# A change to a kernel

A Trainium2 kernel in raw Bass. Each change is traced through the code before it is run; then its result is given, and at the end why.

## The inputs

From the reference program:

~~~python
kernel_name = 'mk_decoder_postln_d1_seqx_r2_85cf12'
~~~

The reference program's inputs, by name, type and shape:

~~~text
x: float32 [8, 512, 512]
ctx_1024: float32 [8, 512, 512]
L0_attn_w_attn: float32 [1024, 512]
L0_attn_b_attn: float32 [1024]
L0_attn_w_k2: float32 [512, 512]
L0_attn_b_k2: float32 [512]
L0_attn_w_proj: float32 [512, 512]
L0_attn_b_proj: float32 [512]
L0_xattn_Wv: float32 [32, 32]
L0_xattn_Wk: float32 [32, 32]
L0_xattn_Wq: float32 [32, 32]
L0_xattn_Wo: float32 [512, 512]
L0_xattn_bo: float32 [512]
L0_ffn_gate_w: float32 [512, 8]
L0_ffn_w0: float32 [512, 512]
L0_ffn_b0: float32 [512]
L0_ffn_w1: float32 [512, 512]
L0_ffn_b1: float32 [512]
~~~

## The kernel

This version passes the check below. Parts that the changes do not touch are left out, as marked.

~~~python
import math
from contextlib import ExitStack
import numpy as np
import concourse.bass as bass
from concourse import mybir
F32 = mybir.dt.float32
F32R = mybir.dt.float32r
BF16 = mybir.dt.bfloat16
ALU = mybir.AluOpType
ACT = mybir.ActivationFunctionType
AX = mybir.AxisListType.X
BATCH, SEQ, DIM, HEADS, EXPERTS = 8, 512, 512, 16, 8
P = 128
HEAD_DIM = DIM // HEADS
TILES = SEQ // P
GROUPS = DIM // P
PER = P // HEAD_DIM
NG = BATCH * GROUPS
SLOTS = TILES * PER
NS = NG * SLOTS
# ... lines 21 to 34 left out
def rows_of(j):
    return slice(HEAD_DIM * j, HEAD_DIM * j + HEAD_DIM)
# ... lines 37 to 54 left out
        self.bank = [ctx.enter_context(nc.psum_tensor(f"bank{i}", [P, 512], F32)) for i in range(8)]
        self.ident = sb("ident", [P, P])
# ... lines 57 to 62 left out
def constants(pool, sh):
    last = sh.future[:, SEQ - P:SEQ]
    pool.memset(sh.ident[:, :], 0.0).then_inc(sh.const, 1)
# ... lines 66 to 78 left out
class Norm:
# ... lines 80 to 84 left out
    def statistics(self, dve, b, k, r):
        if k == 0 and b > 0:
            dve.wait_ge(self.root, 4 * b + 1)
        dve.bn_stats(self.stats[:, k, :], r).then_inc(self.vec, 1)
        dve.wait_ge(self.vec, 8 * b + 2 * k + 1)
        dve.bn_aggr(self.mv[:, k, :], self.stats[:, k, :]).then_inc(self.vec, 1)
    def factors(self, pool, b):
# ... lines 92 to 94 left out
        pool.tensor_scalar(self.rstd[:, :], self.mv[:, :, 1], EPS, None, ALU.add).then_inc(self.root, 1)
# ... lines 96 to 98 left out
        pool.tensor_tensor(self.shift[:, :], self.mv[:, :, 0], self.rstd[:, :], ALU.mult).then_inc(self.root, 1)
        pool.wait_ge(self.root, 4 * b + 4)
        pool.tensor_scalar(self.shift[:, :], self.shift[:, :], -1.0, None, ALU.mult).then_inc(self.root, 1)
# ... lines 102 to 106 left out
class TileNorm:
# ... lines 108 to 112 left out
    def statistics(self, dve, b, k, r):
        t = TILES * b + k
        if b > 0:
            dve.wait_ge(self.root, 4 * (t - TILES) + 5)
        dve.bn_stats(self.stats[:, k, :], r).then_inc(self.vec, 1)
        dve.wait_ge(self.vec, 2 * t + 1)
        dve.bn_aggr(self.mv[:, k, :], self.stats[:, k, :]).then_inc(self.vec, 1)
    def factors(self, pool, b, k):
# ... lines 121 to 124 left out
        pool.tensor_scalar(self.rstd[:, ks], self.mv[:, ks, 1], EPS, None, ALU.add).then_inc(self.root, 1)
# ... lines 126 to 128 left out
        pool.tensor_tensor(self.shift[:, ks], self.mv[:, ks, 0], self.rstd[:, ks], ALU.mult).then_inc(self.root, 1)
        pool.wait_ge(self.root, 4 * t + 4)
        pool.tensor_scalar(self.shift[:, ks], self.shift[:, ks], -1.0, None, ALU.mult).then_inc(self.root, 1)
# ... lines 132 to 139 left out
class SelfPhase:
    def __init__(self, nc, ctx, t):
# ... lines 142 to 155 left out
        self.pt = [sb(f"pt{i}", [P, PER, SEQ]) for i in range(3)]
# ... lines 157 to 160 left out
        self.added = sb("self_added", [P, PER, SEQ])
        self.y_raw = sb("self_y_raw", [P, SEQ])
# ... lines 163 to 165 left out
        self.kq_landed = [[sem(f"qk_landed{r}_{j}") for j in range(PER)] for r in range(3)]
# ... lines 167 to 182 left out
        self.dve_q, self.dve_norm = sem("dve_q"), sem("dve_self_norm")
WEIGHTS = (Q, K, K2)
LANDED = (16 * GROUPS, 16 * (GROUPS + 2), 16 * 2 * GROUPS)
NORM = TILES + 1
SELF_SLOTS = range(-3 * SLOTS, NS + SLOTS)
ROUND_AT = {NS - 2: -1, NS: 0, NS + 7: 1, NS + 12: 2}
# ... lines 189 to 194 stand in the diff
def self_tensor(pe, s, second, third, cw, sh):
    pe.wait_ge(sh.const, CONSTS)
    pe.wait_ge(s.pool_ones, 3)
    for n in SELF_SLOTS:
        g, kt, j = split_slot(n)
        if n in ROUND_AT:
            memory_round_tensor(pe, s, second, third, cw, sh, ROUND_AT[n])
        if 0 <= n < NS:
# ... lines 203 to 212 left out
        if 0 <= m < NS:
# ... lines 214 to 217 left out
        if (kt, j) in PROJECTED:
# ... lines 219 to 221 left out
        if kt == 0 and j == 3 and 0 <= g - 1 < NG:
# ... lines 223 to 228 left out
            if d + 4 > NG:
                pe.wait_ge(s.dve_sh, min(d + 2, NG))
                pe.wait_ge(s.dve_norm, NORM * d)
            for jj in range(PER):
                done = pe.matmul(sh.bank[6][rows_of(jj), :], sh.ones[:, :], s.added[:, jj, :],
                                 start=True, stop=True, skip_group_check=True)
            done.then_inc(s.pe_tot, 1)
        if kt == 2 and j == 2 and 0 <= g + 1 < NG:
# ... lines 237 to 239 left out
                pe.wait_ge(s.act_k2, 2 * NG - 1)
            elif g > LATE_NORM:
                pe.wait_ge(s.dve_sh, g + 1)
            elif g >= 1:
                pe.wait_ge(s.dve_norm, NORM * g)
# ... lines 245 to 250 stand in the diff
    kq, bank = s.kq[g % 3], sh.bank[SELF_MAX[m % 3]]
    keys = P * (qt + 1)
    if qt == 0:
        pe.wait_ge(s.kq_landed[g % 3][j], 48 * (g // 3 + 1))
    if m >= 3:
# ... lines 256 to 258 left out
def self_weighted(pe, s, sh, step):
    g, kt = divmod(step, TILES)
    first, pt = kt * P, s.pt[step % 3]
# ... lines 262 to 266 left out
    for j in range(PER):
        done = pe.matmul(sh.bank[4][rows_of(j), first:SEQ], s.v[g % 2][:, kt, rows_of(j)], pt[:, j, 0:SEQ - first],
                         start=(kt == 0), stop=(kt == TILES - 1), skip_group_check=True)
    done.then_inc(s.pe_pv, 1)
def self_project(pe, s, sh, g, i):
    b, h = divmod(g, GROUPS)
    which, c = divmod(i, GROUPS)
    bank = sh.bank[6 if which == K else 7]
# ... lines 275 to 297 left out
def self_scalar(act, s, second, third, cw, sh):
# ... lines 299 to 304 left out
    for n in SELF_SLOTS:
        g, kt, j = split_slot(n)
# ... lines 307 to 312 left out
        if 0 <= n < NS:
# ... lines 314 to 316 left out
            if j == 0 and step >= 3:
                before = step - 3
                act.wait_ge(s.pe_pv, before + 1)
                act.wait_ge(s.pool_add, 3 * (before // TILES) + max(before % TILES, 1))
                if before % TILES == 0:
                    act.wait_ge(s.act_copied, before // TILES + 1)
# ... lines 323 to 337 left out
        if kt == 1 and j == 0 and 0 <= g - 1 < NG:
            act.wait_ge(s.pe_pv, TILES * g)
            if g >= 2:
                act.wait_ge(s.dve_norm, NORM * (g - 1))
            act.activation(s.y_raw[:, :], sh.bank[4][:, :], ACT.Copy).then_inc(s.act_raw, 1)
# ... lines 343 to 347 left out
        if kt == 2 and j == 1 and 0 <= g < NG:
# ... lines 349 to 351 left out
            act.activation(s.added[:, :, 0:P], s.pt[TILES * g % 3][:, :, 0:P], ACT.Copy).then_inc(s.act_copied, 1)
# ... lines 353 to 359 left out
        if kt == 3 and j == 1 and 0 <= g + 3 < NG:
            d = g + 3
            if d >= 2:
                for jj in range(PER):
                    act.wait_ge(s.kq_landed[(d - 2) % 3][jj], 48 * ((d - 2) // 3 + 1))
# ... lines 365 to 387 left out
def self_weight_low(dve, s, i):
    c, cols, raw = self_weight(s, i)
    dve.wait_ge(s.act_w, i + 1)
    dve.tensor_tensor(s.w_lo[:, c, cols], raw, s.w_hi[:, c, cols].bitcast(F32), ALU.subtract).then_inc(s.dve_w, 1)
# ... lines 392 to 394 left out
def self_vector(dve, s, second, third, cw, sh):
    dve.wait_ge(sh.const, CONSTS)
    for c in range(GROUPS):
        dve.wait_ge(s.act_xt, c + 1)
        dve.tensor_tensor(s.xt_lo[0][:, c, :], s.raw[c][:, :], s.xt_hi[0][:, c, :].bitcast(F32),
                          ALU.subtract).then_inc(s.dve_xt, 1)
# ... lines 401 to 403 left out
    dve.tensor_scalar(s.bias[:, K2 * GROUPS:], s.bias[:, K2 * GROUPS:], KSCALE, None, ALU.mult).then_inc(s.dve_bias, 1)
# ... lines 405 to 409 left out
    for n in SELF_SLOTS:
        g, kt, j = split_slot(n)
# ... lines 412 to 427 left out
        if kt == 0 and j == 2 and 0 <= g + 2 < NG:
# ... lines 429 to 431 left out
            dve.scalar_tensor_tensor(out=st[:, 3, :].bitcast(F32R), in0=sh.bank[6][:, :], scalar=bias_column(s, K, d),
                                     in1=st[:, 2, :], op0=ALU.add, op1=ALU.subtract).then_inc(s.dve_k, 1)
        if 0 <= g - 1 < NG and not LATE_NORM <= g < NG - 1:
            self_norm(dve, s, sh, g - 1, PER * kt + j - PER)
        if kt == 2 and j == 3 and 0 <= g + 1 < NG:
# ... lines 437 to 439 left out
            dve.tensor_tensor(hl[:, 1, :].bitcast(F32R), shift_bank(sh, d)[0:PER * TILES, 0:P], hl[:, 0, :],
                              ALU.subtract).then_inc(s.dve_sh, 1)
        if LATE_NORM <= g < NG - 1:
            self_norm(dve, s, sh, g - 1, PER * kt + j - 11)
        if kt == 3 and j == 2 and 0 <= g + 3 < NG:
# ... lines 445 to 447 left out
            dve.scalar_tensor_tensor(out=st[:, 1, :].bitcast(F32R), in0=sh.bank[7][:, :], scalar=bias_column(s, Q, d),
                                     in1=st[:, 0, :], op0=ALU.add, op1=ALU.subtract).then_inc(s.dve_q, 1)
            if d >= 1:
                dve.wait_ge(s.memory_stored, 16 * d)
            dve.scalar_tensor_tensor(out=s.memory[:, 0, :], in0=sh.bank[7][:, :], scalar=bias_column(s, Q, d),
                                     in1=s.relu[:, :], op0=ALU.add, op1=ALU.subtract).then_inc(s.dve_q, 1)
    arrive(dve, sh.self_done)
def self_norm(dve, s, sh, d, k):
    if 0 <= k < TILES:
        sums = sh.bank[6][:, tile_of(k)]
        dve.wait_ge(s.pe_tot, d + 1)
        dve.reciprocal(sums, sums).then_inc(s.dve_norm, 1)
    if k == TILES:
        dve.wait_ge(s.dve_norm, NORM * d + TILES)
# ... lines 462 to 464 left out
        dve.tensor_tensor(s.y_ar[d % 2][:, :], sh.bank[6][:, :], s.y_raw[:, :], ALU.mult).then_inc(s.dve_norm, 1)
def self_x_low(pool, s, x):
    if GROUPS <= x < NG:
        b, c = divmod(x, GROUPS)
        pool.wait_ge(s.act_xt, x + 1)
        pool.tensor_tensor(s.xt_lo[b % 2][:, c, :], s.raw[c][:, :], s.xt_hi[b % 2][:, c, :].bitcast(F32),
                           ALU.subtract).then_inc(s.pool_xt, 1)
def self_gpsimd(pool, s, second, cw, sh):
# ... lines 473 to 477 left out
    for step in range(NG * TILES):
        g, kt = divmod(step, TILES)
        pt = s.pt[step % 3]
# ... lines 481 to 501 left out
        pool.tensor_tensor(out, old, pt[:, :, 0:SEQ - first], ALU.add).then_inc(s.pool_add, 1)
# ... lines 503 to 505 left out
def self_sync(sp, s, second, third, cw, sh):
# ... lines 507 to 509 left out
    for i in range(3 * GROUPS):
# ... lines 511 to 514 left out
        sp.dma_start(s.pt[i // GROUPS][:, c, :], src).then_inc(s.w_landed[i // GROUPS % 2], 16)
# ... lines 516 to 520 left out
    for n in SELF_SLOTS:
        g, kt, j = split_slot(n)
# ... lines 523 to 558 left out
        if kt == 3 and j == 3 and 0 <= g - 1 < NG:
            d = g - 1
            sp.wait_ge(s.dve_norm, NORM * d + NORM)
# ... lines 562 to 567 left out
    sp.wait_ge(s.pe_mx, NS)
# ... lines 569 to 573 left out
def load_stack(sp, tile, stage, landed, heads=range(PER)):
    for j in heads:
        for band, operands in enumerate(BANDS):
            sp.dma_start(tile[rows_of(band), :, j, :].bitcast(F32), stage[rows_of(j), operands, :]).then_inc(landed[j], 16)
# ... lines 578 to 593 left out
class MemoryPhase:
    def __init__(self, nc, sb, ctx, t, first):
# ... lines 596 to 621 left out
        self.y_hi, self.y_lo = [even[0], odd[0]], [even[1], odd[1]]
# ... lines 623 to 628 left out
        self.pe_ms, self.pe_p, self.pe_pv = sem("pe_ms"), sem("pe_m_state"), sem("pe_m_pv")
        self.pe_yt, self.pe_kt, self.act_kt, self.dve_e = sem("pe_yt"), sem("pe_ka_t"), sem("act_ka_t"), sem("dve_e")
        self.dve_s, self.act_y = sem("dve_m_state"), sem("act_y_hi")
        self.act_ms, self.dve_ms, self.pool_mask = sem("act_ms"), sem("dve_ms"), sem("pool_m_mask")
        self.pool_s, self.dve_y = sem("pool_m_state"), sem("dve_y")
        self.pe_po, self.dve_po, self.pool_x = sem("pe_m_proj"), sem("dve_m_proj"), sem("pool_m_x")
# ... lines 635 to 641 stand in the diff
MEMORY_CONSTS, MEMORY_CONST_PARTS = 10, 6
EARLY_MAX = (19, 21, 22, 23, 24, 25, 27, 28, 29, 30, 31)
LAST = NG - 1
SLOTS_BEHIND = {LAST: (-16, 0), LAST + 1: (0, 2), LAST + 2: (2, 6), LAST + 3: (6, 10), LAST + 4: (10, 14),
                LAST + 5: (14, 18), LAST + 6: (18, 22), LAST + 7: (22, 25)}
CROSS_SLOTS = range(SLOTS_BEHIND[LAST + 7][1], NS + 25)
SPREAD = BATCH - 2
# ... lines 649 to 653 left out
def prepared(i, part):
    d, at = divmod(i - PREPARE, PREPARE_ROUNDS)
# ... lines 656 to 663 left out
def memory_round_tensor(pe, first, s, third, cw, sh, i):
    d = prepared(i, QUERY)
    if prepared(i - 1, QUERY) is not None:
# ... lines 667 to 669 left out
    if i in FOLDS:
        memory_fold(pe, first, s, cw, sh, 2 * FOLDS.index(i))
# ... lines 672 to 677 left out
    if d is not None:
# ... lines 679 to 700 left out
def memory_scores(pe, first, s, sh, g):
# ... lines 702 to 705 left out
    else:
        pe.wait_ge(first.dve_max, NS)
        pe.wait_ge(first.act_exp, NS)
# ... lines 709 to 736 left out
def memory_transposed(pe, first, s, sh, g):
# ... lines 738 to 740 left out
    else:
        pe.wait_ge(first.dve_max, NS)
# ... lines 743 to 753 left out
def memory_fold(pe, first, s, cw, sh, c):
    if c == 0:
        pe.wait_ge(s.fold_landed, FOLDED)
        pe.wait_ge(first.dve_norm, NORM * NG)
# ... lines 758 to 760 left out
def memory_project(pe, s, cw, sh, t):
    b, k = divmod(t, TILES)
    if k == 0:
        pe.wait_ge(s.act_y, GROUPS * (b + 1))
# ... lines 765 to 784 left out
def memory_round_scalar(act, s, third, cw, sh, i):
# ... lines 786 to 800 left out
    if 0 <= i - 1 < NG:
# ... lines 802 to 806 left out
        act.activation(s.y_hi[b % 2][:, h, :], s.y_sum[:, :], ACT.Copy).then_inc(s.act_y, 1)
# ... lines 808 to 836 left out
def memory_round_vector(dve, s, third, cw, sh, i):
    if 0 <= i < NG:
# ... lines 839 to 843 left out
        for j in (0, 1):
            dve.tensor_tensor(s.mt[i % 2][:, j, :, :], sh.bank[j][:, :].rearrange("p (c q) -> p c q", q=P),
                              s.past[:, :].unsqueeze(1).to_broadcast([P, TILES, P]), ALU.mult).then_inc(s.dve_ms, 1)
# ... lines 847 to 852 left out
        dve.tensor_tensor(s.state[i % 2][:, :, :], sh.bank[7][:, 0:P * (TILES - 1)].rearrange("p (c d) -> p c d", d=P),
                          s.own[:, :].unsqueeze(1).to_broadcast([P, TILES - 1, P]), ALU.mult).then_inc(s.dve_s, 1)
    if 0 <= i - 1 < NG:
        g = i - 1
        dve.wait_ge(s.pe_pv, g + 1)
        if g >= 1:
            dve.wait_ge(s.act_y, g)
            dve.wait_ge(s.dve_y, 2 * g)
        dve.tensor_tensor(s.y_sum[:, :], sh.bank[4][:, :], s.y_ar[g % 3][:, ZERO + 1:], ALU.add).then_inc(s.dve_y, 1)
    if 0 <= i + 1 < NG:
# ... lines 863 to 869 left out
        dve.tensor_tensor(s.e[g % 2][:, :, :], s.x[b % 3][:, :, tile_of(h)],
                          sh.bank[5][:, :].rearrange("p (k d) -> p k d", d=P), ALU.subtract).then_inc(s.dve_e, 1)
    if 0 <= i - 1 < NG:
        g = i - 1
        b, h = divmod(g, GROUPS)
        dve.wait_ge(s.act_y, g + 1)
        dve.tensor_tensor(s.y_lo[b % 2][:, h, :], s.y_sum[:, :], s.y_hi[b % 2][:, h, :].bitcast(F32),
                          ALU.subtract).then_inc(s.dve_y, 1)
# ... lines 878 to 899 left out
def memory_small_weights(dve, s, cw):
# ... lines 901 to 903 left out
    dve.tensor_tensor(cw.gate_lo[:, :, :], cw.gate_raw[:, :, :], cw.gate_hi[:, :, :].bitcast(F32),
                      ALU.subtract).then_inc(cw.dve_small, 1)
    dve.tensor_copy(cw.rows[:, :, :], s.rows_raw[:, :, :]).then_inc(cw.dve_small, 1)
    dve.wait_ge(cw.dve_small, 3)
    dve.tensor_tensor(cw.rows[32:33, :, :], s.rows_raw[32:33, :, :], cw.rows[32:33, :, :].bitcast(F32),
                      ALU.subtract).then_inc(cw.dve_small, 1)
def memory_constants(pool, s, cw, part):
# ... lines 911 to 924 left out
    if part == 5:
        for j in range(PER):
            pool.wait_ge(s.pool_const, 6 + j)
            pool.memset(s.own[rows_of(j), rows_of(j)], SCALE_MEMORY).then_inc(s.pool_const, 1)
        pool.wait_ge(s.pool_const, MEMORY_CONSTS)
def memory_gpsimd(pool, s, third, cw, sh):
    for i in MEMORY_ROUNDS:
        if 0 <= i < NG:
# ... lines 933 to 939 left out
            for c in (1, 2):
                if c == 2:
                    pool.wait_ge(s.pool_s, 2 * i + 1)
                pool.tensor_tensor(state[:, c, :], state[:, c, :], state[:, c - 1, :], ALU.add).then_inc(s.pool_s, 1)
        if i == 3:
            pool.wait_ge(s.fold_landed, FOLDED)
            pool.tensor_scalar(s.bproj[:, :], s.bproj[:, :], 2.0, None, ALU.mult).then_inc(s.pool_const, 1)
# ... lines 947 to 949 left out
        if 0 <= t < BATCH * TILES:
# ... lines 951 to 953 left out
            pool.tensor_tensor(x, x, s.bproj[:, :], ALU.add).then_inc(s.pool_x, 1)
# ... lines 955 to 969 left out
def memory_prelude_sync(sp, first, s, cw, at):
# ... lines 971 to 987 left out
    if 3 <= at < 9:
        i, half = 2 - (at - 3) // 2, (at - 3) % 2
        for j in (2 * half, 2 * half + 1):
            sp.dma_start(s.fold[rows_of(j), i, rows_of(j)], t[("wq", "wk", "wv")[i]]).then_inc(s.fold_landed, 16)
# ... lines 992 to 1051 left out
class CrossPhase:
    def __init__(self, nc, ctx, t, first, second, weights_end):
# ... lines 1054 to 1064 left out
        self.ln2, self.ln3 = TileNorm(nc, sb, sem, "ln2"), TileNorm(nc, sb, sem, "ln3")
        sb = Place(nc, STACKS, second.even)
        self.added = sb("cross_added", [P, PER, SEQ])
        self.y_hi = sb("cy_hi", [P, GROUPS, SEQ], F32R)
# ... lines 1069 to 1073 left out
        self.y_lo = y_low
        self.tanh = [sb(f"tanh{i}", [P, DIM]) for i in range(2)]
# ... lines 1076 to 1082 left out
        self.pt = [sb(f"cpt{i}", [P, PER, SEQ]) for i in range(3)]
        self.v = [sb(f"cv{i}", [P, TILES, P]) for i in range(2)]
        self.y_raw = [sb("cross_y_raw0", [P, SEQ]), y_raw1]
# ... lines 1086 to 1091 left out
        self.x3 = Place(nc, ATTENTION + LAST_FREE * STACK_BYTES, TOP)("x3", [P, TILES, DIM])
# ... lines 1093 to 1097 left out
        self.act_wo, self.act_y, self.pool_y = sem("act_wo"), sem("act_cy"), sem("pool_cy")
# ... lines 1099 to 1106 left out
        self.dve_norm = sem("dve_cross_norm")
        self.pe_po, self.pe_x2t, self.pe_gate, self.pe_lt = sem("pe_po"), sem("pe_x2t"), sem("pe_gate"), sem("pe_logits")
        self.pe_ex, self.dve_po, self.dve_x2t, self.act_x2t = sem("pe_ex"), sem("dve_po"), sem("dve_x2t"), sem("act_x2t")
        self.act_lt, self.act_gate, self.pool_x2 = sem("act_lt"), sem("act_gate"), sem("pool_x2")
        self.act_tanh, self.dve_u, self.act_w = sem("act_tanh"), sem("dve_u"), sem("act_w")
        self.dve_gate, self.act_exp_hi, self.pool_exp_lo = sem("dve_gate"), sem("act_experts"), sem("pool_experts")
        self.weight_landed = first.w_landed
LAST_BATCH = BATCH - 1
def behind(n):
    b, r = divmod(n, BATCH_SLOTS)
    return [(bb, r + more) for bb, more in ((b - 1, 0), (b - 2, BATCH_SLOTS)) if 0 <= bb < LAST_BATCH]
# ... lines 1118 to 1124 left out
UNITS, UNIT_SLOTS = 2 * TILES, 3
GATE_FIRST, GATE_OPS = 9, 15
SPLIT_EXPERT = tuple(range(29, 29 + 10 * 2 * GROUPS, 10))
Y_HIGH, Y_LOW = (36, 48, 60, 74), (37, 51, 66, 75)
def y_part(n, slots):
    for c, slot in enumerate(slots):
        b, r = divmod(n - slot, BATCH_SLOTS)
        if r == 0 and 0 <= b < BATCH:
            return GROUPS * b + c
# ... lines 1134 to 1142 stand in the diff
    return sh.bank[CROSS_MAX_FIRST[m % 3] if m < THREE_BANKS else CROSS_MAX[m % 2]]
def stack_landed(eng, s, d, j):
    before = (NG + 2 - d % 3) // 3
    eng.wait_ge(s.kq_landed[d % 3][j], 48 * (before + d // 3 + 1))
def cross_max(pe, s, sh, m):
    gm, jm, qt = split_slot(m)
# ... lines 1149 to 1166 left out
def cross_slot_tensor(pe, second, s, cw, sh, n):
    g, kt, j = split_slot(n)
    if 0 <= n < NS:
# ... lines 1170 to 1182 left out
    if SLOT_MAX <= m < NS:
# ... lines 1184 to 1196 left out
def cross_weighted(pe, second, s, sh, step):
    g, kt = divmod(step, TILES)
# ... lines 1199 to 1205 left out
    for j in range(PER):
        done = pe.matmul(sh.bank[4][rows_of(j), :], s.v[g % 2][:, kt, rows_of(j)], s.pt[step % 3][:, j, :],
                         start=(kt == 0), stop=(kt == TILES - 1), skip_group_check=True)
    done.then_inc(s.pe_pv, 1)
def cross_x1t(pe, s, sh, d):
    pe.wait_ge(s.x1g_landed[d % 2], 16 * (d // 2 + 1))
    for k in range(TILES):
        done = pe.transpose(sh.bank[5][:, tile_of(k)], s.x1g[d % 2][:, k, :], sh.ident[:, :])
# ... lines 1214 to 1217 left out
def cross_group(pe, s, cw, sh, g, at):
    bank = sh.bank[5]
# ... lines 1220 to 1223 left out
        cross_query(pe, s, cw, sh, 5, g + 2)
    if at == 4 and 0 <= g - 1 < NG:
        if g + 2 < NG:
            pe.wait_ge(s.dve_q, g + 3)
        else:
# ... lines 1229 to 1235 stand in the diff
                                 stop=(i == len(parts) - 1), skip_group_check=True)
        done.then_inc(s.pe_tot, 1)
    if at == 11 and 0 <= g + 1 < NG:
        d, n16 = g + 1, PER * TILES
        pe.wait_ge(s.dve_max, max(n16 * (d + 1), SLOT_MAX))
        if g >= 1:
            pe.wait_ge(s.dve_norm, (TILES + 1) * g)
        else:
            pe.wait_ge(s.dve_q, g + 3)
        pe.transpose(bank[0:n16, 0:P], s.negmax[d % 2][:, :], sh.ident[:, :]).then_inc(s.pe_sh, 1)
def cross_bias(pe, cw, bank, i):
    pe.matmul(bank[:, :], cw.row_ones[:, :], cw.rows[:, i, :], start=True, stop=False)
def cross_batch(pe, second, s, cw, sh, b, slot):
    if slot in PROJECT:
        k, c = PROJECT[slot]
        bank = sh.bank[6 + k % 2]
        if c == 0:
            if k < 2:
                if b >= 1:
                    pe.wait_ge(s.dve_u, UNITS * b - 1 + k)
                else:
                    pe.wait_ge(second.dve_po, BATCH * TILES)
# ... lines 1258 to 1264 left out
        if k == 0:
            pe.wait_ge(s.pool_y, GROUPS * b + c + 1)
# ... lines 1267 to 1269 left out
    if slot in TRANSPOSE:
# ... lines 1271 to 1276 left out
        for c in range(GROUPS):
            done = pe.transpose(sh.bank[6 + k % 2][:, tile_of(c)], s.x2[:, k, tile_of(c)], sh.ident[:, :])
# ... lines 1279 to 1297 left out
def cross_expert(pe, s, cw, sh, b, slot, half):
# ... lines 1299 to 1302 left out
    bank = sh.bank[6 + u % 2]
    if third == 0 and half == 0:
# ... lines 1305 to 1308 left out
        elif u == 1:
            pe.wait_ge(s.dve_gate, GATE_OPS * (b + 1))
        else:
            pe.wait_ge(s.dve_u, UNITS * b + u - 1)
# ... lines 1313 to 1338 left out
def cross_slot_scalar(act, second, s, cw, sh, n):
    g, kt, j = split_slot(n)
# ... lines 1341 to 1345 left out
    if at == 5 and 0 <= g - 1 < NG:
        act.wait_ge(s.pe_pv, TILES * g)
        if g >= 3:
            act.wait_ge(s.pool_y, g - 2)
        act.activation(s.y_raw[(g - 1) % 2][:, :], sh.bank[4][:, :], ACT.Copy).then_inc(s.act_raw, 1)
    e = y_part(n, Y_HIGH)
    if e is not None:
        act.wait_ge(s.dve_norm, (TILES + 1) * (e + 1))
        if e >= GROUPS:
            act.wait_ge(s.pe_po, TILES * (e // GROUPS))
        act.activation(s.y_hi[:, e % GROUPS, :], s.y_raw[e % 2][:, :], ACT.Copy).then_inc(s.act_y, 1)
# ... lines 1357 to 1365 left out
    if n in SPLIT_WO:
        c = SPLIT_WO.index(n)
        act.wait_ge(second.pe_po, TILES * (BATCH - 1))
        act.activation(s.wo_hi[:, c, :], cw.wo[:, c, :], ACT.Copy).then_inc(s.act_wo, 1)
    if n in SPLIT_EXPERT:
        i = SPLIT_EXPERT.index(n)
        w, c = divmod(i, GROUPS)
# ... lines 1373 to 1377 left out
        act.activation(s.e_hi[:, w, c, :], s.tanh[c % 2][:, :], ACT.Copy).then_inc(s.act_exp_hi, 1)
    for b, slot in behind(n):
        cross_batch_scalar(act, s, sh, b, slot)
    if 0 <= n < NS:
        step = n // PER
        if j == 0 and step >= 3:
# ... lines 1384 to 1390 stand in the diff
            act.wait_ge(second.x1_stored[2], 16 * 2)
        act.wait_ge(s.pe_st, n + 1)
        act.activation(s.pt[step % 3][:, j, :], sh.bank[2 + n % 2][:, :], ACT.Exp,
                       scale=SCALE_CROSS).then_inc(s.act_exp, 1)
def cross_batch_scalar(act, s, sh, b, slot):
    if slot in APPLY:
        k = APPLY.index(slot)
        s.ln2.apply(act, b, k, s.x2[:, k, :], s.x2[:, k, :])
    if slot - 1 in TRANSPOSE:
        k = TRANSPOSE.index(slot - 1)
        if k == 0 and b >= 1:
            act.wait_ge(s.pe_ex, UNITS * b)
# ... lines 1403 to 1409 left out
    if slot == LOGITS + 2:
        act.wait_ge(s.dve_gate, GATE_OPS * b + GATE_FIRST)
        act.activation(gate_scratch(sh.bank[7], 1), s.ge[:, :, :], ACT.Exp).then_inc(s.act_gate, 1)
    u, r = divmod(slot - EXPERT - UNIT_SLOTS, UNIT_SLOTS)
    if r == 0 and 0 <= u < UNITS:
        act.wait_ge(s.pe_ex, UNITS * b + u + 1)
        if UNITS * b + u >= 2:
            act.wait_ge(s.pool_x2, UNITS * b + u - 1)
        act.activation(s.tanh[u % 2][:, :], sh.bank[6 + u % 2][:, :], ACT.Tanh, scale=0.5).then_inc(s.act_tanh, 1)
    if r == 2 and 0 <= u < UNITS:
        k, i = divmod(u, 2)
        act.wait_ge(s.dve_u, UNITS * b + u + 1)
        act.wait_ge(s.dve_gate, GATE_OPS * (b + 1))
        act.activation(s.tanh[i][:, :], s.tanh[i][:, :], ACT.Copy, scale=s.w[i][:, k:k + 1]).then_inc(s.act_w, 1)
    if slot in APPLY3:
        k = APPLY3.index(slot)
        s.ln3.apply(act, b, k, s.x2[:, k, :], s.x2[:, k, :])
def gate_scratch(bank, i, tiles=TILES):
    n = tiles * EXPERTS
    return bank[:, n * i:n * i + n].rearrange("p (k x) -> p k x", x=EXPERTS)
def gate_column(bank, i, tiles=TILES):
# ... lines 1431 to 1436 left out
def cross_query_low(dve, s, sh, bank, d):
    dve.wait_ge(s.act_q, d + 1)
    dve.tensor_tensor(s.stage[:, 1, :].bitcast(F32R), sh.bank[bank][:, :], s.stage[:, 0, :],
                      ALU.subtract).then_inc(s.dve_q, 1)
def cross_slot_vector(dve, s, sh, n):
# ... lines 1442 to 1445 left out
    if 5 <= at < 5 + TILES and 0 <= g - 1 < NG:
        sums = sh.bank[5][:, tile_of(at - 5)]
        dve.wait_ge(s.pe_tot, g)
        dve.reciprocal(sums, sums).then_inc(s.dve_norm, 1)
    if at == 9 and 0 <= g - 1 < NG:
        e = g - 1
# ... lines 1452 to 1457 stand in the diff
        dve.wait_ge(s.act_sh, e + 1)
        dve.tensor_tensor(hl[:, 1, :].bitcast(F32R), sh.bank[5][0:PER * TILES, 0:P], hl[:, 0, :],
                          ALU.subtract).then_inc(s.dve_sh, 1)
    for b, slot in behind(n):
        cross_batch_vector(dve, s, sh, b, slot)
    m = n + CROSS_LEAD
    if SLOT_MAX <= m < NS:
        cross_max_taken(dve, s, sh, m)
def cross_batch_vector(dve, s, sh, b, slot):
    if slot in ADD:
# ... lines 1468 to 1470 left out
        dve.tensor_tensor(s.x2[:, k, :], sh.bank[6 + k % 2][:, :], s.x2[:, k, :], ALU.add).then_inc(s.dve_po, 1)
    if slot - 1 in ADD:
        k = ADD.index(slot - 1)
        dve.wait_ge(s.dve_po, TILES * b + k + 1)
        s.ln2.statistics(dve, b, k, s.x2[:, k, :])
# ... lines 1476 to 1481 left out
    if slot == LOGITS + 3:
        cross_gate_weights(dve, s, sh.bank[7], b, UNITS * b)
    u, r = divmod(slot - EXPERT - UNIT_SLOTS - 1, UNIT_SLOTS)
    if r == 0 and 0 <= u < UNITS:
        tanh = s.tanh[u % 2]
        dve.wait_ge(s.act_tanh, UNITS * b + u + 1)
        dve.scalar_tensor_tensor(out=tanh[:, :], in0=tanh[:, :], scalar=1.0, in1=sh.bank[6 + u % 2][:, :],
                                 op0=ALU.add, op1=ALU.mult).then_inc(s.dve_u, 1)
    if slot in STATS3:
        k = STATS3.index(slot)
        dve.wait_ge(s.pool_x2, UNITS * b + 2 * k + 2)
        s.ln3.statistics(dve, b, k, s.x2[:, k, :])
def cross_gate_first(dve, s, bank, at, k0=0, tiles=TILES):
    n, ks = GATE_OPS * at, slice(k0, k0 + tiles)
    logits, beats = gate_scratch(bank, 0, tiles), gate_column(bank, 0, tiles)
    if at >= 1:
        dve.wait_ge(s.dve_gate, n)
    dve.reduce_max(s.g_max[:, ks], logits, AX).then_inc(s.dve_gate, 1)
    dve.tensor_copy(s.lg[:, ks, :], logits).then_inc(s.dve_gate, 1)
    dve.reduce_max(s.g_rest[:, ks], logits[:, :, 1:EXPERTS], AX).then_inc(s.dve_gate, 1)
    dve.wait_ge(s.dve_gate, n + 1)
    dve.tensor_tensor(s.ge[:, ks, :], logits, s.g_max[:, ks].unsqueeze(2).to_broadcast([P, tiles, EXPERTS]),
                      ALU.subtract).then_inc(s.dve_gate, 1)
    dve.wait_ge(s.dve_gate, n + 2)
    second = s.lg[:, ks, 1]
    dve.tensor_tensor(s.gb[:, ks, :], logits, second.unsqueeze(2).to_broadcast([P, tiles, EXPERTS]),
                      ALU.is_gt).then_inc(s.dve_gate, 1)
    dve.wait_ge(s.dve_gate, n + 3)
    dve.tensor_tensor(s.keep[0][:, ks], logits[:, :, 0], s.g_rest[:, ks], ALU.is_ge).then_inc(s.dve_gate, 1)
    dve.wait_ge(s.dve_gate, n + 5)
    dve.tensor_tensor(s.gb[:, ks, 0], logits[:, :, 0], second, ALU.is_ge).then_inc(s.dve_gate, 1)
    dve.wait_ge(s.dve_gate, n + 7)
    dve.reduce_sum(beats, s.gb[:, ks, :], AX).then_inc(s.dve_gate, 1)
    dve.wait_ge(s.dve_gate, n + 8)
    dve.tensor_scalar(s.keep[1][:, ks], beats, 1.0, None, ALU.is_equal).then_inc(s.dve_gate, 1)
def cross_gate_weights(dve, s, bank, at, units, k0=0, tiles=TILES):
# ... lines 1518 to 1520 left out
    dve.reduce_sum(s.g_rest[:, ks], powers, AX).then_inc(s.dve_gate, 1)
    dve.wait_ge(s.dve_gate, n + 10)
    dve.reciprocal(s.g_sum[:, ks], s.g_rest[:, ks]).then_inc(s.dve_gate, 1)
    dve.wait_ge(s.dve_gate, n + 11)
    for i in range(2):
        dve.scalar_tensor_tensor(out=gate_column(bank, 1 + i, tiles), in0=powers[:, :, i], scalar=0.5, in1=s.g_sum[:, ks],
                                 op0=ALU.mult, op1=ALU.mult).then_inc(s.dve_gate, 1)
    if units:
        dve.wait_ge(s.act_w, units)
    for i in range(2):
        dve.wait_ge(s.dve_gate, n + 12 + i)
        dve.tensor_tensor(s.w[i][:, ks], gate_column(bank, 1 + i, tiles), s.keep[i][:, ks], ALU.mult).then_inc(s.dve_gate, 1)
def cross_constants(pool, s, cw):
# ... lines 1534 to 1536 left out
    pool.memset(s.ln3.power[:, :], -0.5).then_inc(s.ln3.root, 1)
    pool.wait_ge(s.ln2.root, 1)
    pool.wait_ge(s.ln3.root, 1)
# ... lines 1540 to 1543 left out
def cross_key_low(pool, s, d):
    pool.wait_ge(s.act_k, d + 1)
    pool.tensor_tensor(s.stage[:, 3, :].bitcast(F32R), s.stage[:, 3, :], s.stage[:, 2, :],
                       ALU.subtract).then_inc(s.pool_k, 1)
def cross_slot_gpsimd(pool, s, cw, n):
    g, kt, j = split_slot(n)
    step = n // PER
    for b, slot in behind(n):
        if slot in FACTORS:
            s.ln2.factors(pool, b, FACTORS.index(slot))
        u, r = divmod(slot - EXPERT - 2 * UNIT_SLOTS, UNIT_SLOTS)
        if r == 0 and 0 <= u < UNITS:
            x = s.x2[:, u // 2, :]
            pool.wait_ge(s.act_w, UNITS * b + u + 1)
            if u == 0:
                pool.wait_ge(s.pe_x2t, GROUPS * (b + 1))
            elif u % 2 == 1:
                pool.wait_ge(s.pool_x2, UNITS * b + u)
            pool.tensor_tensor(x, x, s.tanh[u % 2][:, :], ALU.add).then_inc(s.pool_x2, 1)
        if slot in FACTORS3:
            s.ln3.factors(pool, b, FACTORS3.index(slot))
    if n % SLOTS == 14 and 3 <= g + 3 < NG:
        cross_key_low(pool, s, g + 3)
    if n - 1 in SPLIT_EXPERT:
        i = SPLIT_EXPERT.index(n - 1)
        w, c = divmod(i, GROUPS)
        pool.wait_ge(s.act_exp_hi, i + 1)
        pool.tensor_tensor(s.e_lo[:, w, c, :], s.tanh[c % 2][:, :], s.e_hi[:, w, c, :].bitcast(F32),
                           ALU.subtract).then_inc(s.pool_exp_lo, 1)
    if n - 1 in SPLIT_WO:
        c = SPLIT_WO.index(n - 1)
        pool.wait_ge(s.act_wo, c + 1)
# ... lines 1576 to 1586 stand in the diff
            old = s.pt[(step - 1) % 3]
            if g >= 1:
                pool.wait_ge(s.pe_tot, g)
        else:
            pool.wait_ge(s.pool_add, pool_adds(g, kt - 1))
        pool.tensor_tensor(s.added[:, :, :], old[:, :, :], s.pt[step % 3][:, :, :], ALU.add).then_inc(s.pool_add, 1)
def cross_sync(sp, second, s, sh):
    for n in CROSS_SLOTS:
        cross_slot_sync(sp, second, s, sh, n)
    for k in range(TILES):
        cross_store(sp, s, LAST_BATCH, k, s.x3)
    for i in range(2):
        sp.wait_ge(s.out_stored[i], 16 * 2 * BATCH)
def cross_store(sp, s, b, k, x):
    sp.wait_ge(s.ln3.applied, TILES * b + k + 1)
# ... lines 1602 to 1604 left out
def cross_slot_sync(sp, second, s, sh, n):
# ... lines 1606 to 1646 left out
    if n == NS + 1:
        sp.wait_ge(s.pe_st, NS - SLOTS)
        sp.wait_ge(s.pe_mx, NS)
# ... lines 1650 to 1660 left out
def cross_load_keys(sp, s, d):
    b, h = divmod(d, GROUPS)
# ... lines 1663 to 1666 left out
def cross_load_expert(sp, s, i):
    w, c = divmod(i, GROUPS)
    sp.dma_start(s.tanh[c % 2][:, :], s.t[f"w{w}_t"][tile_of(c), :]).then_inc(s.weight_landed[c % 2], 16)
# ... lines 1670 to 1674 left out
def cross_load_x1_group(sp, second, s, g):
    b, h = divmod(g, GROUPS)
# ... lines 1677 to 1681 left out
def cross_load_v(sp, s, g):
    b, h = divmod(g, GROUPS)
    src = s.t["ctx"][b].rearrange("(k p) d -> p k d", p=P)[:, :, tile_of(h)]
    sp.dma_start(s.v[g % 2][:, :, :], src).then_inc(s.v_landed[g % 2], 16)
def tail_tensor(pe, s, cw, sh):
    pe.wait_ge(s.act_exp, NS)
    pe.wait_ge(s.dve_max, NS)
# ... lines 1689 to 1698 left out
        for i in range(2):
            tail_expert(pe, s, cw, sh, 2 * k + i)
        if k + 2 < TILES:
            tail_transposed(pe, s, sh, k + 2)
def tail_project(pe, s, cw, sh, k, chunks):
    b = LAST_BATCH
# ... lines 1705 to 1711 stand in the diff
def tail_transposed(pe, s, sh, k):
    pe.wait_ge(s.ln2.applied, TILES * LAST_BATCH + k + 1)
    if k == 0:
        pe.wait_ge(s.act_raw, NG)
    elif k == 1:
        pe.wait_ge(s.dve_norm, (TILES + 1) * NG)
    else:
        pe.wait_ge(s.dve_x2t, GROUPS * LAST_BATCH + k - 1)
    for c in range(GROUPS):
        done = pe.transpose(sh.bank[4 + k % 2][:, tile_of(c)], s.x3[:, k, tile_of(c)], sh.ident[:, :])
    done.then_inc(s.pe_x2t, 1)
def tail_gate(pe, s, cw, sh, k):
    pe.wait_ge(s.dve_x2t, GROUPS * LAST_BATCH + k + 1)
    pe.wait_ge(s.dve_po, TILES * LAST_BATCH + k + 1)
# ... lines 1726 to 1729 left out
def tail_expert(pe, s, cw, sh, u):
    k, i = divmod(u, 2)
    bank = sh.bank[6 + u % 2]
    pe.wait_ge(s.dve_u, UNITS * LAST_BATCH + u - 1)
    cross_bias(pe, cw, bank, 1 + i)
    for c in range(GROUPS):
        done = None
        for x, w in ((s.x2t_hi, s.e_hi), (s.x2t_lo, s.e_hi), (s.x2t_hi, s.e_lo)):
            done = pe.matmul(bank[:, :], x[:, c, tile_of(k)], w[:, i, c, :], start=False,
                             stop=(c == GROUPS - 1 and w is s.e_lo))
    done.then_inc(s.pe_ex, 1)
def tail_scalar(act, s, sh):
    b = LAST_BATCH
    for k in range(TILES):
        s.ln2.apply(act, b, k, s.x3[:, k, :], s.x3[:, k, :])
        if k in (1, 2):
            if k == 1:
                act.wait_ge(s.pe_ex, UNITS * LAST_BATCH)
            x2t_high(act, s, sh.bank[4 + (k - 1) % 2], b, k - 1)
    for k in range(TILES):
        act.wait_ge(s.dve_gate, GATE_OPS * (b + k) + GATE_FIRST)
        act.activation(gate_scratch(sh.bank[k], 1, 1), s.ge[:, k:k + 1, :], ACT.Exp).then_inc(s.act_gate, 1)
        tail_tanh(act, s, sh, 2 * k)
        tail_weigh(act, s, 2 * k)
        tail_tanh(act, s, sh, 2 * k + 1)
        if k + 2 < TILES:
# ... lines 1756 to 1762 stand in the diff
    act.activation(s.x2t_hi[:, :, tile_of(k)], bank[:, :].rearrange("p (c q) -> p c q", q=P),
                   ACT.Copy).then_inc(s.act_x2t, 1)
def tail_tanh(act, s, sh, u):
    n = UNITS * LAST_BATCH + u
    act.wait_ge(s.pe_ex, n + 1)
    act.wait_ge(s.pool_x2, n - 1)
    act.activation(s.tanh[u % 2][:, :], sh.bank[6 + u % 2][:, :], ACT.Tanh, scale=0.5).then_inc(s.act_tanh, 1)
def tail_weigh(act, s, u):
    k, i = divmod(u, 2)
    act.wait_ge(s.dve_u, UNITS * LAST_BATCH + u + 1)
    act.wait_ge(s.dve_gate, GATE_OPS * (LAST_BATCH + k + 1))
    act.activation(s.tanh[i][:, :], s.tanh[i][:, :], ACT.Copy, scale=s.w[i][:, k:k + 1]).then_inc(s.act_w, 1)
def tail_vector(dve, s, sh):
    b = LAST_BATCH
    for k in range(TILES):
        dve.wait_ge(s.x1_landed[k % 2], 16 * (2 * b + k // 2 + 1))
        dve.wait_ge(s.pe_po, TILES * b + k + 1)
        dve.tensor_tensor(s.x3[:, k, :], sh.bank[k][:, :], s.x3[:, k, :], ALU.add).then_inc(s.dve_po, 1)
        dve.wait_ge(s.dve_po, TILES * b + k + 1)
        s.ln2.statistics(dve, b, k, s.x3[:, k, :])
        if k >= 2:
            x2t_low(dve, s, sh.bank[4 + k % 2], b, k - 2)
    for k in range(TILES):
        dve.wait_ge(s.pe_gate, b + k + 1)
        cross_gate_first(dve, s, sh.bank[k], b + k, k, 1)
        cross_gate_weights(dve, s, sh.bank[k], b + k, UNITS * b, k, 1)
        tail_silu(dve, s, sh, 2 * k)
        if k >= 1:
            tail_statistics(dve, s, k - 1)
# ... lines 1792 to 1798 stand in the diff
                      s.x2t_hi[:, :, tile_of(k)].bitcast(F32), ALU.subtract).then_inc(s.dve_x2t, 1)
def tail_silu(dve, s, sh, u):
    tanh = s.tanh[u % 2]
# ... lines 1802 to 1807 stand in the diff
def tail_gpsimd(pool, s):
# ... lines 1809 to 1815 stand in the diff
        if u % 2 == 1:
            pool.wait_ge(s.pool_x2, UNITS * b + u)
        pool.tensor_tensor(x, x, s.tanh[u % 2][:, :], ALU.add).then_inc(s.pool_x2, 1)
        if u >= 2 and u % 2 == 0:
            s.ln3.factors(pool, b, u // 2 - 1)
    s.ln3.factors(pool, b, TILES - 1)
def build(nc, t):
    with ExitStack() as sems:
        sh = Shared(nc, sems)
# ... lines 1825 to 1830 left out
        with nc.Block() as block:
            @block.tensor
            def _(pe):
# ... lines 1834 to 1837 left out
            def _(act):
# ... lines 1839 to 1842 left out
            def _(dve):
# ... lines 1844 to 1847 left out
            def _(pool):
# ... lines 1849 to 1853 left out
            def _(sp):
# ... lines 1855 to 1857 left out
SCRATCH = {"y_ar": [BATCH, DIM, SEQ], "memory": [BATCH, GROUPS, P, 4, SEQ], "x1": [BATCH, SEQ, DIM]}
# ... lines 1859 to 1888 left out
~~~

## The check

Each version is built for the chip and then run in the instruction-level simulator with its race detector on. The run must end, and the outputs must be finite and agree with the reference within bounds. A version can fail by a data race, a semaphore race, a deadlock, NaN or inf, wrong values, a read of memory that it has not written, or a refusal by the build. The simulator fills memory that was never written with NaN and refuses most reads of bytes that still belong to an earlier tile.

## Change 1, to the kernel above

~~~diff
--- before.py
+++ after.py
@@ -189,6 +189,7 @@
 PRELUDE, LOADS = NS - 35, (NS - 31, NS - 30) + tuple(range(NS - 19, NS - 9))
 PROJECTED = {(0, 0): (2, 7), (0, 1): (2, 8), (0, 2): (2, 9), (0, 3): (2, 10), (1, 1): (2, 11), (2, 0): (3, 0),
              (2, 1): (3, 1), (2, 2): (3, 2), (3, 0): (3, 3), (3, 1): (3, 4), (3, 2): (3, 5), (3, 3): (3, 6)}
+KEPT_BUSY = range(NS - 36, NS - 4)
 LATE_NORM = NG - 3
 def shift_bank(sh, d):
     return sh.bank[7 if d > LATE_NORM else 6]
@@ -245,6 +246,9 @@
             else:
                 pe.wait_ge(s.dve_k, g + 3)
             pe.transpose(shift_bank(sh, d)[0:n16, 0:P], s.negmax[d % 2][:, :], sh.ident[:, :]).then_inc(s.pe_sh, 1)
+        if n in KEPT_BUSY and (kt, j) not in ((0, 3), (2, 3)):
+            for _ in range(2):
+                pe.matmul(sh.bank[7][:, 2 * P:3 * P], sh.ident[:, :], sh.ident[:, :], start=True, stop=True)
     arrive(pe, sh.self_done)
 def self_scores(pe, s, sh, m):
     g, j, qt = split_slot(m)
@@ -635,7 +639,7 @@
         self.pool_const, self.dve_wp, self.act_wp = sem("pool_m_const"), sem("dve_wp"), sem("act_wp")
 SCALE_MEMORY = 0.5 * LEAK * SCALE_SELF
 MEMORY_ROUNDS = range(-1, NG + GROUPS + 3)
-SPLITS, FOLDS = (0, 1), (3, 4)
+SPLITS, FOLDS = (3, 4), (3, 4)
 FOLDED = 16 * (3 * PER + 1 + GROUPS)
 SMALL = 5
 BEHIND = GROUPS + 1
@@ -1134,9 +1138,9 @@
     return None
 SPLIT_WO = (4, 5, 6, 7)
 SLOT_MAX, THREE_BANKS = 2 * len(EARLY_MAX), 4 * SLOTS
-SUMMED = 2
+SUMMED = (0, 1, NG - 1)
 def pool_adds(g, kt):
-    return 3 * g - min(g, SUMMED) + min(kt, 2 if g < SUMMED else 3)
+    return 3 * g - sum(summed < g for summed in SUMMED) + min(kt, 2 if g in SUMMED else 3)
 def max_bank(sh, m):
     if m < SLOT_MAX:
         return sh.bank[6 - m % 2]
@@ -1229,7 +1233,7 @@
             pe.wait_ge(s.dve_sh, min(g + 1, NG))
             pe.wait_ge(s.dve_norm, (TILES + 1) * (g - 1))
         pe.wait_ge(s.pool_add, pool_adds(g - 1, 3))
-        parts = [s.added] + ([s.pt[(TILES * g - 1) % 3]] if g - 1 < SUMMED else [])
+        parts = [s.added] + ([s.pt[(TILES * g - 1) % 3]] if g - 1 in SUMMED else [])
         for i, part in enumerate(parts):
             for jj in range(PER):
                 done = pe.matmul(bank[rows_of(jj), :], sh.ones[:, :], part[:, jj, :], start=(i == 0),
@@ -1384,7 +1388,7 @@
             before = step - 3
             act.wait_ge(s.pe_pv, before + 1)
             act.wait_ge(s.pool_add, pool_adds(before // TILES, max(before % TILES, 1)))
-            if before % TILES == 3 and before // TILES < SUMMED:
+            if before % TILES == 3 and before // TILES in SUMMED:
                 act.wait_ge(s.pe_tot, before // TILES + 1)
         if n == 0:
             act.wait_ge(second.pe_pv, NG)
@@ -1452,6 +1456,10 @@
         dve.wait_ge(s.dve_norm, (TILES + 1) * e + TILES)
         dve.wait_ge(s.act_raw, e + 1)
         dve.tensor_tensor(s.y_raw[e % 2][:, :], sh.bank[5][:, :], s.y_raw[e % 2][:, :], ALU.mult).then_inc(s.dve_norm, 1)
+    if y_part(n, Y_LOW) == NG - 1:
+        dve.wait_ge(s.act_y, NG)
+        dve.tensor_tensor(s.y_lo[GROUPS - 1][:, :], s.y_raw[(NG - 1) % 2][:, :],
+                          s.y_hi[:, GROUPS - 1, :].bitcast(F32), ALU.subtract).then_inc(s.dve_norm, 1)
     if at == 12 and 0 <= g + 1 < NG:
         e = g + 1
         hl = s.shift[e % 2]
@@ -1576,11 +1584,11 @@
         pool.tensor_tensor(s.wo_lo[:, c, :], cw.wo[:, c, :], s.wo_hi[:, c, :].bitcast(F32),
                            ALU.subtract).then_inc(cw.pool_zero, 1)
     e = y_part(n, Y_LOW)
-    if e is not None:
+    if e is not None and e < NG - 1:
         pool.wait_ge(s.act_y, e + 1)
         pool.tensor_tensor(s.y_lo[e % GROUPS][:, :], s.y_raw[e % 2][:, :], s.y_hi[:, e % GROUPS, :].bitcast(F32),
                            ALU.subtract).then_inc(s.pool_y, 1)
-    if 0 <= n < NS and j == PER - 1 and 1 <= kt <= (2 if g < SUMMED else 3):
+    if 0 <= n < NS and j == PER - 1 and 1 <= kt <= (2 if g in SUMMED else 3):
         pool.wait_ge(s.act_exp, PER * (step + 1))
         old = s.added
         if kt == 1:
@@ -1705,7 +1713,10 @@
     for c in chunks:
         if c == 0:
             cross_bias(pe, cw, sh.bank[k], 0)
-        pe.wait_ge(s.pool_y, GROUPS * b + c + 1)
+        if c == GROUPS - 1:
+            pe.wait_ge(s.dve_norm, (TILES + 1) * NG + 1)
+        else:
+            pe.wait_ge(s.pool_y, GROUPS * b + c + 1)
         done = cross_project(pe, s, sh.bank[k], k, c)
         if c == GROUPS - 1:
             done.then_inc(s.pe_po, 1)
@@ -1756,7 +1767,8 @@
             x2t_high(act, s, sh.bank[4 + k % 2], b, k + 2)
         if k >= 1:
             s.ln3.apply(act, b, k - 1, s.x3[:, k - 1, :], s.x3[:, k - 1, :])
-        tail_weigh(act, s, 2 * k + 1)
+        if k < TILES - 1:
+            tail_weigh(act, s, 2 * k + 1)
     s.ln3.apply(act, b, TILES - 1, s.x3[:, TILES - 1, :], s.x3[:, TILES - 1, :])
 def x2t_high(act, s, bank, b, k):
     act.wait_ge(s.pe_x2t, TILES * b + k + 1)
@@ -1792,7 +1804,9 @@
         tail_silu(dve, s, sh, 2 * k + 1)
         if k + 2 < TILES:
             x2t_low(dve, s, sh.bank[4 + k % 2], b, k + 2)
-    tail_statistics(dve, s, TILES - 1)
+    tail_weighed(dve, s)
+    dve.wait_ge(s.dve_u, UNITS * BATCH + 1)
+    s.ln3.statistics(dve, b, TILES - 1, s.x3[:, TILES - 1, :])
 def x2t_low(dve, s, bank, b, k):
     dve.wait_ge(s.act_x2t, TILES * b + k + 1)
     dve.tensor_tensor(s.x2t_lo[:, :, tile_of(k)], bank[:, :].rearrange("p (c q) -> p c q", q=P),
@@ -1802,6 +1816,13 @@
     dve.wait_ge(s.act_tanh, UNITS * LAST_BATCH + u + 1)
     dve.scalar_tensor_tensor(out=tanh[:, :], in0=tanh[:, :], scalar=1.0, in1=sh.bank[6 + u % 2][:, :],
                              op0=ALU.add, op1=ALU.mult).then_inc(s.dve_u, 1)
+def tail_weighed(dve, s):
+    k, i = divmod(UNITS - 1, 2)
+    dve.wait_ge(s.dve_u, UNITS * BATCH)
+    dve.wait_ge(s.dve_gate, GATE_OPS * (LAST_BATCH + k + 1))
+    dve.wait_ge(s.pool_x2, UNITS * BATCH - 1)
+    dve.scalar_tensor_tensor(out=s.x3[:, k, :], in0=s.tanh[i][:, :], scalar=s.w[i][:, k:k + 1], in1=s.x3[:, k, :],
+                             op0=ALU.mult, op1=ALU.add).then_inc(s.dve_u, 1)
 def tail_statistics(dve, s, k):
     dve.wait_ge(s.pool_x2, UNITS * LAST_BATCH + 2 * k + 2)
     s.ln3.statistics(dve, LAST_BATCH, k, s.x3[:, k, :])
@@ -1809,7 +1830,7 @@
     b = LAST_BATCH
     for k in range(TILES):
         s.ln2.factors(pool, b, k)
-    for u in range(UNITS):
+    for u in range(UNITS - 1):
         x = s.x3[:, u // 2, :]
         pool.wait_ge(s.act_w, UNITS * b + u + 1)
         pool.wait_ge(s.pe_x2t, GROUPS * b + u // 2 + 1)
~~~

### Trace

**Step 1. Inventory, in diff order.**
- `KEPT_BUSY = range(NS - 36, NS - 4)`: new constant, 476..507.
- `self_tensor`: two extra fp32 matmuls per slot into `sh.bank[7][:, 256:384]`, with no wait and no increment.
- `SPLITS`: (0, 1) becomes (3, 4), moving the memory phase's weight split rounds (`act_wp`, `dve_wp`).
- `SUMMED`: the number 2 becomes (0, 1, 31). `pool_adds`, `parts`, the `pe_tot` wait and the Pool add condition follow; they touch `added`, `pt`, `pool_add`.
- `cross_slot_vector`: DVE computes the last `y_lo[3]` and increments `dve_norm`. Pool skips e = 31.
- `tail_project`: the last chunk waits on `dve_norm`.
- Tail: `tail_weigh` of u = 7 is dropped on ACT and Pool's loop is cut to 7. `tail_weighed` on DVE writes `x3[:, 3, :]` and increments `dve_u`; the statistics wait for it.

**Step 2. The counts of `SUMMED`.** NG = 32, TILES = 4. `pool_adds(1,3)` = 3-1+2 = 4. `pool_adds(2,3)` = 6-2+3 = 7. `pool_adds(30,3)` = 90-2+3 = 91. `pool_adds(31,3)` = 93-2+2 = 93. Pool makes 2+2+29·3+2 = 93 adds, so the counts agree. For the total of group 31, PE adds `s.pt[(TILES * g - 1) % 3]` = pt[127 % 3] = pt[1], which is step 127's buffer. No step 130 exists to overwrite it. ACT's extra wait concerns groups 0 and 1 only, since group 31's step 127 is never a `before`. The numbers close here.

**Step 3. The last low part of y.** `y_part(n, Y_LOW) == 31` needs b = 7, c = 3, n = 448+75 = 523, inside `CROSS_SLOTS` (to 536). The normalisation of e = 31 is at n = 521 (g = 32, at = 9) and brings `dve_norm` to 160. ACT's high copy is at 522 and waits for (4+1)·32 = 160. DVE at 523 waits `act_y` 32 and its increment makes 161. `tail_project` waits (TILES + 1) * NG + 1 = 161. The old reader of `y_lo[3]` is PE on batch 6. ACT waited `pe_po` 4·7 = 28 before its high copy, so `act_y` 32 carries that order to DVE. Both inputs are SBUF, full height, starting at partition 0. The last `y_raw` wait is `pool_y` 30 while Pool reaches 31. No cycle appears.

**Step 4. The tail.** Pool's u = 0..6 brings `pool_x2` to 63. `tail_tanh` of u = 7 waits 62. `tail_statistics` for k = 0..2 waits at most 62. DVE's `tail_weighed` has k = 3, i = 1 and waits `dve_u` 64 (silu of u = 7 done), `dve_gate` 15·11 = 165 (7·15 plus 4·15), and `pool_x2` 63 (Pool's add of u = 6 into `x3[:, 3, :]` done). It increments to 65, and the statistics wait UNITS * BATCH + 1 = 65. Skipped `act_w` 64 has no printed waiter: Pool's last is 63, the weights wait 56. Pool's `factors(pool, b, 2)` still runs at u = 6 and `factors(…, 3)` after the loop. ACT applies k = 3 only after the statistics chain. This part holds.

**Step 5. The split rounds.** The consumer bodies of `SPLITS` (in lines 808 to 836 and 878 to 899) are left out. The printed `BEHIND` = 5 suggests projection begins at round 5, after round 4. Nothing printed shows a fault.

**Step 6. The extra matmuls: operands and data.** `sh.ident` is [128, 128] F32, covered by `pe.wait_ge(sh.const, CONSTS)`. The output is 128 columns in one bank, start and stop both set, legal. Columns 256:384 miss the shift columns 0:128. Projections have ended by 476: the last Q and K2 ones belong to d = 31, at g = 28 and g = 29, kt ≤ 1 (n ≤ 469). The first memory round is at 510. No partial sum in bank 7 is cleared.

**Step 7. The extra matmuls: who else touches bank 7?** `shift_bank` gives bank 7 for d > 29, so d = 30 and 31.
- d = 30: PE transposes at g = 29, kt 2, j 2, n = 474. DVE reads `shift_bank(sh, d)[0:PER * TILES, 0:P]` in its slot 475.
- d = 31: transpose at n = 490, DVE read in slot 491.

These reads are at partitions 0..15, quadrant 0. The new matmul writes all four quadrants of the same bank. The Trainium skill's PSUM page states that TensorE writing and VectorE reading one bank and quadrant at once collide even on disjoint columns, and that guarding is by bank × quadrant.

**Step 8. Is there a wait between them?** Take d = 31. After the transpose at 490, slot 491 is skipped as (2, 3), and 492 (kt 3, j 0) issues two matmuls. Skipping a slot in PE's program is only issue distance; DVE's slot 491 runs on another queue. The first printed PE wait for `dve_sh` 32 is `pe.wait_ge(s.dve_sh, min(d + 2, NG))` at (0, 3) of g = 31, d = 30, n = 499. Slots 492..498 lie ahead of it. From 496 the scores of group 31 need its shift, which may order them through the load, but 492..495 still score group 30. For d = 30 the printed wait for 31 is at n = 483, and dummies stand at 476 onward.

**Step 9. Could another wait carry the order?** Score banks bind PE to ACT's exponentials, but ACT's printed waits on DVE here are `dve_norm` ones of older groups. Those do not include DVE's shift subtraction. Maximum banks bind PE to `dve_max`. A maximum must be taken before the transpose of its group, and `m < NS` ends them: all 512 maxima are needed by the transpose at 490, so no fresh `dve_max` wait can appear at 492. Lines 203 to 221 are left out, so a hidden wait cannot be excluded. The passing code protects the same bank with `elif g > LATE_NORM: pe.wait_ge(s.dve_sh, g + 1)` before its next transpose.

**Step 10. Weighing.** The sums, the last y part and the tail close by count. The open place is the unguarded write of bank 7 in slots 476.. and 492..495 against DVE's read of the shift. It leaves the data intact, so a value error is not expected, nor a hang. The forecast is a PSUM bank conflict reported as a race. The doubt is the hidden PE waits, and whether an overlap must really occur in time.

Verdict before the run: it fails with a data race (chance of passing: 42 in 100).

### Result

The version failed with a data race.

~~~text
PsumBankConflict: PSUM bank conflict (core 0): PE WRITE(bank7) and the earlier Activation READ(bank7) both use PSUM bank 7, partitions 0-31, and nothing orders them: the earlier instruction is Activation instruction #770 and engine PE is only synchronized with Activation instructions through #768.
Prior Instruction I-14342 : ACT Activation wait:S[self_shift_landed2]>=320 out=[dt.float32r@self_shift_78_set:[[256, 16], [1, 128]]] in=[dt.float32@bank7_set:[[512, 16], [1, 128]], 0, 1, 0] func=ActivationFunctionType.Copy  update:S[act_self_shift]++1
Current Instruction I-4512 :  PE Matmult out=[dt.float32@bank7_set+256:[[512, 128], [1, 128]]] in=[dt.float32@ident_49_set:[[128, 128], [1, 128]], dt.float32@ident_49_set:[[128, 128], [1, 128]]] start_tensor_calc=True stop_tensor_calc=True tile_size=(128, 128) tile_position=(0, 0) 
~~~

## Trying a fix

PE's filler matmul writes bank 7, columns 256:384, while Activation instruction #770, the Copy of 16 partitions of the shift, may still read the bank; PE knows Activation only through #768. Steps 7 and 8 name DVE as the reader and, as slots, 492..495 for d = 31 and 476 onward for d = 30, and do not mention the fillers of slot 490. There (kt 2, j 2) PE transposes d = 31 into `shift_bank`, and the new `if n in KEPT_BUSY` block, skipping only (0, 3) and (2, 3), writes the same bank directly afterwards. Slots from 476 follow the transpose of d = 30 at 474 likewise. The repair tried here keeps fillers out of slot 490, where waiting for the following DVE slot could deadlock, and requires `dve_sh` 31 before 490 and 32 after. DVE's subtraction reads the Copy's `hl[:, 0, :]`, so `dve_sh` covers both readers.

~~~diff
--- before.py
+++ after.py
@@ -247,5 +247,6 @@
                 pe.wait_ge(s.dve_k, g + 3)
             pe.transpose(shift_bank(sh, d)[0:n16, 0:P], s.negmax[d % 2][:, :], sh.ident[:, :]).then_inc(s.pe_sh, 1)
-        if n in KEPT_BUSY and (kt, j) not in ((0, 3), (2, 3)):
+        if n in KEPT_BUSY and (kt, j) not in ((0, 3), (2, 2), (2, 3)):
+            pe.wait_ge(s.dve_sh, NG if n > NS - 22 else NG - 1)
             for _ in range(2):
                 pe.matmul(sh.bank[7][:, 2 * P:3 * P], sh.ident[:, :], sh.ident[:, :], start=True, stop=True)
~~~

Slots 476..489 now follow both reads of shift 30, and slots 492..507 both reads of shift 31; slot 490 issues no filler. DVE subtracts in slots 475 and 491, before its norm work there, so the waits should not close a cycle. Left-out waits of ACT and DVE could still do so. The moved `SPLITS` rounds rest on hidden lines and may hold a second fault; the printed counts of the other parts close. Chance of passing: 80 in 100.

The patched version passed the check.

The run confirms that filler matmuls behind `dve_sh` 31 or 32, with none in slot 490, pass; the patched version was not run on a chip. The patch cures the fault, giving up the fillers' freedom to run beside the shift's readers and the two fillers of each (2, 2) slot in `KEPT_BUSY`. Those slots are 490 and also 506, where no transpose is issued because `g + 1 < NG` fails, so the skip at 506 is not needed for this fault. That `dve_sh` covers ACT's Copy rests on left-out lines of DVE, as does the deadlock feared at 490. No run tested the wait or the skip alone.

## Why change 1 failed

The deciding rule is in the message and the Trainium skill's PSUM page: different engines on one bank and 32-partition quadrant must be ordered, even on disjoint columns. Before the change, the next printed PE write of bank 7 after the transpose of d = 30 came at slot 490, behind `pe.wait_ge(s.dve_sh, g + 1)`.

On a chip, an overlap in time raises `PSUM_COLLISION`, and a colliding read mostly returns wrong data. Whether these two overlap there is not run.

The trace in hindsight. The forecast was right. Steps 7 and 8 decided it: bank 7, all four quadrants, no wait on the reader before the write. They named DVE's subtraction; the reported partner is ACT's high copy of the shift, whose line is left out. The message does not say whether DVE's read was unordered too.

Step 10 has a statement that is false for the chip: "It leaves the data intact", so that no value error is expected; the PSUM page says colliding readers mostly get wrong data. Step 8 does not mention that slot 490 itself is (2, 2), which is not skipped, so two of the added matmuls follow the transpose of d = 31 in that same slot, ahead of 492.

The slots 474, 490, 483 and 499, the counts 93, 161, 63, 165 and 65 recount correctly. Steps 5, 8 and 9 leaned on left-out lines; the result settles that no hidden wait ordered PE behind ACT's copy. The patched version keeps the `SPLITS`, `SUMMED` and tail edits, so those doubts close for the simulator.

To carry over. When filler matmuls are added to a PSUM bank, list every ACT and VectorE read or write of that bank by 32-partition quadrant, and require for each either an ordering wait or disjoint quadrants; disjoint columns do not separate them.
